# A change to a kernel

A Trainium2 kernel in raw Bass for eight cores. Each change is traced through the code before it is run; then its result is given, and at the end why.

## The inputs

From the reference program:

~~~python
kernel_name = 'mk_adj_resnorm_d2_adj_r2_c2de1d'
~~~

The reference program's inputs, by name, type and shape, before any split over the cores:

~~~text
x: float32 [128, 64, 512]
adj: float32 [64, 64]
L0_gnn_W_lang: float32 [512, 512]
L0_gnn_W_grav: float32 [512, 512]
L0_gnn_W_V: float32 [512, 512]
L0_gnn_W_O: float32 [512, 512]
L0_gnn_gate_logit: float32 []
L0_gnn_log_sigma: float32 []
L1_gnn_bias: float32 [512]
~~~

## The kernel

This version passes the check below. Parts that the changes do not touch are left out, as marked.

~~~python
from contextlib import ExitStack
import concourse.bass as bass
from concourse import mybir
CORES = 8
GRAPHS, NODES, DIM = 128, 64, 512
PART = 128
TOKENS = GRAPHS * NODES // CORES
BLOCK = 512
NB = TOKENS // BLOCK
TPB = BLOCK // PART
TILES = TOKENS // PART
DC = DIM // PART
SQUARE = 32
QUADRANTS = PART // SQUARE
WARM_UP = 8
SMALL_COLS = 2 * NODES + 2
EPS = 1e-8
LN_EPS = 1e-5
LANG, GRAV = 0, 1
# ... lines 20 to 26 stand in the diff
GRAV_STEPS = ("TURN_A TURN_B SUM_1 SUM_2 SUM_3 SUM_4 SUM_5 SUM_6 SUM_7 SUM WHOLE_A WHOLE DIAG SQ TURNED ROWS DIST MASKED "
              "DEG DEG_MAX DEG_INV FACTOR SCALED").split()
K_STEPS = "K_SUM K_TURNED".split()
def build(nc, x, xT, w_langT, w_gravT, w_v, w_oT, small, bias, out):
    fp32, fp32r = mybir.dt.float32, mybir.dt.float32r
    ALU, ACT, AX = mybir.AluOpType, mybir.ActivationFunctionType, mybir.AxisListType
    x_blk = x.rearrange("(s t p) d -> s p t d", t=TPB, p=PART)
    out_tile = out.rearrange("(t p) d -> t p d", p=PART)
    with ExitStack() as ctx:
        def sb(name, shape, dt=fp32):
            return ctx.enter_context(nc.sbuf_tensor(name, shape, dt))
        def sem(name):
            return ctx.enter_context(nc.semaphore(name))
# ... lines 40 to 46 stand in the diff
        lang_hi, lang_lo = split_pair("lang")
        grav_hi, grav_lo = split_pair("grav")
        v_hi, v_lo = split_pair("v")
        o_hi, o_lo = split_pair("o")
        hT_split = [split_pair(f"hT{b}") for b in range(NB)]
        hT_hi, hT_lo = [p[0] for p in hT_split], [p[1] for p in hT_split]
        M_hi, M_lo = lang_hi, lang_lo
        zT = sb("zT", [PART, DC, 2, 2, BLOCK], fp32r)
        y_hi = [zT[:, t // 2, t % 2, 0, :] for t in range(TILES)]
# ... lines 56 to 64 stand in the diff
        scale_turned = [sb(f"scale_turned{w}", [PART, TPB, SQUARE]) for w in range(2)]
        scale_cols = [sb(f"scale_cols{w}", [PART, TPB, NODES]) for w in range(2)]
        K = sb("K", [PART, TPB, NODES])
        K_turned = sb("K_turned", [PART, TPB, NODES])
        KT = sb("KT", [PART, TPB, PART])
# ... lines 70 to 86 stand in the diff
        scale = [sb(f"scale{w}", [PART, TPB]) for w in range(2)]
# ... lines 88 to 101 stand in the diff
                     for w in range(2) for p in range(2)]
        mix_bank = gram_bank + [ring[0][:, :], ring[1][:, :]] + gram_bank[:2]
        attend_bank = [ring[2][:, :], ring[3][:, :]]
        def fill_bank(n):
            if n in (DC, DC + 1):
                return gram_bank[2 + n - DC]
            if n >= Y_FILL:
                return ring[(n - Y_FILL) % 2][:, :]
            return ring[n % 4][:, :]
        def bank_before(n):
            earlier = [m for m in range(n) if m not in (DC, DC + 1) and m % 4 == n % 4]
# ... lines 113 to 120 left out
        bias_loaded = sem("bias_loaded")
        x_loaded = [sem(f"x_loaded{b}") for b in range(NB)]
        out_stored = sem("out_stored")
        lang_hi_ready = sem("lang_hi_ready")
        split_hi = sem("split_hi")
        split_lo = sem("split_lo")
        split_lo_pool = sem("split_lo_pool")
        exps_ready = sem("exps_ready")
        dve_setup = sem("dve_setup")
        pool_setup = sem("pool_setup")
        filled = sem("filled")
        taken_hi = sem("taken_hi")
        taken_lo = sem("taken_lo")
        gram_filled = sem("gram_filled")
        lang_step = sem("lang_step")
        grav_step = sem("grav_step")
        k_step = sem("k_step")
        scale_own = [sem(f"scale_own{w}") for w in range(2)]
        scale_off = [sem(f"scale_off{w}") for w in range(2)]
        rnorm_ready = sem("rnorm_ready")
        exp_ready = sem("exp_ready")
        kt_diag = sem("kt_diag")
        kt_off = sem("kt_off")
# ... lines 144 to 166 stand in the diff
            return 2 * b + w
        def lang_at(b, name):
            return len(LANG_STEPS) * b + LANG_STEPS.index(name) + 1
        def grav_at(b, name):
            return len(GRAV_STEPS) * b + GRAV_STEPS.index(name) + 1
        def k_at(b, name):
            return len(K_STEPS) * b + K_STEPS.index(name) + 1
        def low_square(q, m):
            dst = KT[q * SQUARE:(q + 1) * SQUARE, :, m * SQUARE:(m + 1) * SQUARE]
            src = K_turned[m * SQUARE:(m + 1) * SQUARE, :, q % 2 * SQUARE:(q % 2 + 1) * SQUARE]
            return dst, src
        def scale_square(w, q, m):
            dst = scale_cols[w][q * SQUARE:(q + 1) * SQUARE, :, m % 2 * SQUARE:(m % 2 + 1) * SQUARE]
            return dst, scale_turned[w][m * SQUARE:(m + 1) * SQUARE, :, :]
        block = ctx.enter_context(nc.Block())
        @block.sync
        def _(sp):
            for c in range(DC):
                rows = slice(c * PART, (c + 1) * PART)
                sp.dma_start(lang_raw[:, c, :], w_langT[rows, :]).then_inc(lang_loaded[c], 16)
                sp.dma_start(hT_raw0[:, c, :], xT[0, c]).then_inc(hT0_loaded[c], 16)
            for c in range(DC):
                sp.dma_start(grav_raw[:, c, :], w_gravT[c * PART:(c + 1) * PART, :]).then_inc(grav_loaded[c], 16)
# ... lines 190 to 205 stand in the diff
                else:
                    sp.wait_ge(out_ready, t + 1)
                sp.dma_start(out_tile[t], o[t]).then_inc(out_stored, 16)
            sp.wait_ge(out_stored, 16 * TILES)
        @block.tensor
        def _(pe):
            def three_pass(dst, terms, done):
                last = None
                for n, (a_hi, a_lo, b_hi, b_lo) in enumerate(terms):
                    pe.matmul(dst, a_hi, b_hi, start=n == 0, stop=False)
                    pe.matmul(dst, a_hi, b_lo, start=False, stop=False)
                    last = pe.matmul(dst, a_lo, b_hi, start=False, stop=n == len(terms) - 1)
                last.then_inc(done, 1)
            def z_fill(b, w, j):
                n = z_number(b, w, j)
                w_hi, w_lo = ((lang_hi, lang_lo), (grav_hi, grav_lo))[w]
                if n not in (DC, DC + 1):
                    pe.wait_ge(taken_lo, bank_before(n) + 1)
                sl = slice(j * PART, (j + 1) * PART)
                for k in range(DC):
                    if b == 0 and j == 0:
                        pe.wait_ge(split_lo, LANG_HT0 + k + 1)
                    if b == 1 and w == 0 and j == 0:
                        pe.wait_ge(split_lo_pool, k + 1)
                    pe.matmul(fill_bank(n), w_hi[:, k, sl], hT_hi[b][:, k, :], start=k == 0, stop=False)
                    pe.matmul(fill_bank(n), w_hi[:, k, sl], hT_lo[b][:, k, :], start=False, stop=False)
                    last = pe.matmul(fill_bank(n), w_lo[:, k, sl], hT_hi[b][:, k, :], start=False, stop=k == DC - 1)
                last.then_inc(filled, 1)
            def gram_fill(b, w):
                if b == 0 and w == GRAV:
                    pe.wait_ge(taken_lo, DC + 2)
                if b > 0 and w == LANG:
                    pe.wait_ge(lang_step, lang_at(b - 1, "WHOLE"))
                if b > 0 and w == GRAV:
                    pe.wait_ge(grav_step, grav_at(b - 1, "WHOLE"))
                for k in range(DC):
                    pe.wait_ge(taken_lo, z_number(b, w, k) + 1)
                    for t in range(TPB):
                        sl = slice(t * PART, (t + 1) * PART)
                        last = pe.matmul(gram[w][:, t, :, :], zT[:, k, w, 0, sl], zT[:, k, w, :, sl],
                                         start=k == 0 and t % 2 == 0, stop=k == DC - 1, skip_group_check=True)
                last.then_inc(gram_filled, 1)
            def m_fill(i):
                n = M_FILL + i
                pe.wait_ge(taken_lo, n - DC + 1)
                if i == 0:
                    pe.wait_ge(split_lo_pool, 3 * DC)
                sl = slice(i * PART, (i + 1) * PART)
                three_pass(fill_bank(n), [(v_hi[:, k, sl], v_lo[:, k, sl], o_hi[:, k, :], o_lo[:, k, :])
                                          for k in range(DC)], filled)
            def y_fill(t):
                n = Y_FILL + t
                if t >= 2:
                    pe.wait_ge(taken_lo, n - 1)
                b, sl = t // TPB, slice(t % TPB * PART, (t % TPB + 1) * PART)
                for c in range(DC):
                    if t == 0:
                        pe.wait_ge(taken_lo, M_FILL + max(c + 1, 2))
                    pe.matmul(fill_bank(n), hT_hi[b][:, c, sl], M_hi[:, c, :], start=c == 0, stop=False)
                    pe.matmul(fill_bank(n), hT_hi[b][:, c, sl], M_lo[:, c, :], start=False, stop=False)
                    last = pe.matmul(fill_bank(n), hT_lo[b][:, c, sl], M_hi[:, c, :], start=False, stop=c == DC - 1)
                last.then_inc(filled, 1)
# ... lines 268 to 298 stand in the diff
            for k in range(DC):
                pe.wait_ge(lang_hi_ready, k + 1)
                pe.wait_ge(split_hi, k + 1)
                for j in range(DC):
                    sl = slice(j * PART, (j + 1) * PART)
                    pe.matmul(fill_bank(j), lang_hi[:, k, sl], hT_hi[0][:, k, :], start=k == 0, stop=False)
                pe.wait_ge(split_lo, 2 * k + 2)
                for j in range(DC):
                    sl = slice(j * PART, (j + 1) * PART)
                    pe.matmul(fill_bank(j), lang_hi[:, k, sl], hT_lo[0][:, k, :], start=False, stop=False)
                    last = pe.matmul(fill_bank(j), lang_lo[:, k, sl], hT_hi[0][:, k, :], start=False, stop=k == DC - 1)
# ... lines 310 to 319 left out
            z_fill(1, LANG, 2)
            z_fill(1, LANG, 3)
            z_fill(1, GRAV, 0)
            gram_fill(1, LANG)
            z_fill(1, GRAV, 1)
            z_fill(1, GRAV, 2)
            z_fill(1, GRAV, 3)
            m_fill(0)
            gram_fill(1, GRAV)
            m_fill(1)
            m_fill(2)
# ... lines 331 to 354 stand in the diff
            mix(7)
        @block.scalar
        def _(act):
            def split(raw, hi, c, loaded):
                act.wait_ge(loaded, 16)
                act.activation(hi[:, c, :], raw[:, c, :], ACT.Copy).then_inc(split_hi, 1)
            def take(n, dst):
                act.wait_ge(filled, n + 1)
                act.activation(dst, fill_bank(n), ACT.Copy).then_inc(taken_hi, 1)
            def take_z(b, w, j):
                if b > 0 and j == 0:
                    act.wait_ge(gram_filled, gram_number(b - 1, w) + 1)
                take(z_number(b, w, j), zT[:, j, w, 0, :])
            def take_m(i):
                take(M_FILL + i, M_hi[:, i, :])
            def take_y(t):
                if t == 0:
                    act.wait_ge(gram_filled, 2 * NB)
                take(Y_FILL + t, y_hi[t])
            def scale_squares(b, w):
                if w == LANG:
                    act.wait_ge(lang_step, lang_at(b, "TURNED"))
                else:
                    act.wait_ge(grav_step, grav_at(b, "TURNED"))
                for q in range(QUADRANTS):
                    dst, src = scale_square(w, q, q)
                    act.activation(dst, src, ACT.Copy).then_inc(scale_own[w], 1)
            def exponentials(b):
                if b == 0:
                    act.wait_ge(dve_setup, NEG_C_DONE)
                act.wait_ge(grav_step, grav_at(b, "DIST"))
                act.activation(S[GRAV][:, :, :], S[GRAV][:, :, :], ACT.Exp, scale=neg_c[:, 0:1]).then_inc(exp_ready, 1)
            def kt_squares(b):
                if b > 0:
                    act.wait_ge(kt_lo_ready, b)
                act.wait_ge(k_step, k_at(b, "K_TURNED"))
                for q in range(QUADRANTS):
                    dst, src = low_square(q, q)
                    act.activation(dst, src, ACT.Copy).then_inc(kt_diag, 1)
            def kt_high(b):
# ... lines 395 to 411 stand in the diff
                split(grav_raw, grav_hi, c, grav_loaded[c])
            act.wait_ge(small_loaded, 16)
            act.activation(wtmp[:, 0:1], gate_in, ACT.Exp, scale=-1.0).then_inc(exps_ready, 1)
            act.activation(wtmp[:, 1:2], sigma_in, ACT.Exp, scale=-2.0).then_inc(exps_ready, 1)
            for j in range(DC):
                take_z(0, LANG, j)
            for c in range(DC):
                split(hT_raw1, hT_hi[1], c, hT1_loaded[c])
            take_z(0, GRAV, 0)
            split(v_raw, v_hi, 0, v_loaded[0])
            split(o_raw, o_hi, 0, o_loaded[0])
# ... lines 423 to 437 left out
            take_z(1, LANG, 3)
            take_z(1, GRAV, 0)
            kt_squares(0)
            kt_high(0)
            take_z(1, GRAV, 1)
            take_z(1, GRAV, 2)
            scale_squares(1, LANG)
            take_z(1, GRAV, 3)
            take_m(0)
            take_m(1)
            take_m(2)
# ... lines 449 to 481 stand in the diff
            out_tile_norm(6)
        @block.vector
        def _(dve):
            def split_lang(c):
                dve.wait_ge(lang_loaded[c], 16)
                dve.tensor_copy(lang_hi[:, c, :], lang_raw[:, c, :]).then_inc(lang_hi_ready, 1)
                dve.wait_ge(lang_hi_ready, c + 1)
                dve.tensor_tensor(lang_lo[:, c, :], lang_raw[:, c, :], lang_hi[:, c, :].bitcast(fp32), ALU.subtract)\
                    .then_inc(split_lo, 1)
            def split(raw, hi, lo, c, n):
                dve.wait_ge(split_hi, n)
                dve.tensor_tensor(lo[:, c, :], raw[:, c, :], hi[:, c, :].bitcast(fp32), ALU.subtract)\
                    .then_inc(split_lo, 1)
            def take(n, hi, lo):
                dve.wait_ge(taken_hi, n + 1)
                dve.tensor_tensor(lo, fill_bank(n), hi.bitcast(fp32), ALU.subtract).then_inc(taken_lo, 1)
            def take_z(b, w, j):
                take(z_number(b, w, j), zT[:, j, w, 0, :], zT[:, j, w, 1, :])
            def take_m(i):
                take(M_FILL + i, M_hi[:, i, :], M_lo[:, i, :])
            def take_y(t):
                take(Y_FILL + t, y_hi[t], y_lo[t])
            def gate_and_width():
                dve.wait_ge(exps_ready, 2)
                dve.tensor_scalar(wtmp[:, 2:3], wtmp[:, 0:1], 1.0, None, ALU.add).then_inc(dve_setup, 1)
                dve.tensor_scalar(neg_c[:, :], wtmp[:, 1:2], -0.5, None, ALU.mult).then_inc(dve_setup, 1)
# ... lines 508 to 510 left out
                dve.tensor_scalar(gain[:, 1:2], gain[:, 0:1], -1.0, 1.0, ALU.mult, ALU.add).then_inc(dve_setup, 1)
                dve.tensor_scalar(wtmp[:, 3:4], gain[:, 0:1], 0.0, None, ALU.add).then_inc(dve_setup, 1)
            eye_b = eye.unsqueeze(1).to_broadcast([PART, TPB, NODES])
            mask_t = mask[:, :].unsqueeze(1).to_broadcast([PART, TPB, NODES])
            def over_cols(v):
                return v[:, :].unsqueeze(2).to_broadcast([PART, TPB, NODES])
            step = [lang_step, grav_step]
            at = [lang_at, grav_at]
            def turn_gram(b, w):
                dve.wait_ge(gram_filled, gram_number(b, w) + 1)
                for g in range(2):
                    rows = slice(g * NODES, (g + 1) * NODES)
                    dve.transpose(turned[w][rows, :, :], gram[w][rows, :, 1, rows]).then_inc(step[w], 1)
            def sum_gram(b, w):
                dve.wait_ge(step[w], at[w](b, "TURN_B"))
                for q in range(QUADRANTS):
                    g, rows = q // 2, slice(q * SQUARE, (q + 1) * SQUARE)
                    for c in range(2):
                        mirror = slice((2 * g + c) * SQUARE, (2 * g + c + 1) * SQUARE)
                        cols, turned_cols = slice(c * SQUARE, (c + 1) * SQUARE), slice(
                            q % 2 * SQUARE, (q % 2 + 1) * SQUARE)
                        dve.tensor_tensor(S[w][rows, :, cols], gram[w][rows, :, 0, mirror],
                                          turned[w][mirror, :, turned_cols], ALU.add).then_inc(step[w], 1)
            def whole_gram(b, w):
                dve.wait_ge(step[w], at[w](b, "SUM"))
                for g in range(2):
                    rows = slice(g * NODES, (g + 1) * NODES)
                    dve.tensor_tensor(S[w][rows, :, :], gram[w][rows, :, 1, rows], S[w][rows, :, :], ALU.add)\
                        .then_inc(step[w], 1)
            def diagonal(b, w):
                if b == 0:
                    dve.wait_ge(small_loaded, 16)
                dve.wait_ge(step[w], at[w](b, "WHOLE"))
                dve.tensor_tensor(D[w][:, :, :], S[w][:, :, :], eye_b, ALU.mult).then_inc(step[w], 1)
            def squares(b, w):
                dve.wait_ge(step[w], at[w](b, "DIAG"))
                dve.reduce_sum(scale[w][:, :], D[w][:, :, :], AX.X).then_inc(step[w], 1)
            def turn_scale(b, w):
                dve.transpose(scale_turned[w][:, :, :], scale[w][:, :].unsqueeze(2).to_broadcast([PART, TPB, SQUARE]))\
                    .then_inc(step[w], 1)
            def column_factors(b, w):
                dve.wait_ge(step[w], at[w](b, "TURNED"))
                for q in range(QUADRANTS):
                    dst, src = scale_square(w, q, q ^ 1)
                    dve.tensor_copy(dst, src).then_inc(scale_off[w], 1)
# ... lines 556 to 558 left out
            def lang_squares_max(b):
                dve.wait_ge(lang_step, lang_at(b, "SQ"))
                dve.tensor_scalar(sq_max[:, :], scale[LANG][:, :], EPS * EPS, None, ALU.max).then_inc(lang_step, 1)
            def lang_positive(b):
                if b == 0:
                    dve.wait_ge(pool_setup, MASK_DONE)
                dve.wait_ge(lang_step, lang_at(b, "DIAG"))
                dve.scalar_tensor_tensor(S[LANG][:, :, :], S[LANG][:, :, :], 0.0, mask_t, ALU.max, ALU.mult)\
                    .then_inc(lang_step, 1)
# ... lines 568 to 570 left out
            def lang_rows(b):
                dve.wait_ge(lang_step, lang_at(b, "POSITIVE"))
                dve.tensor_tensor(S[LANG][:, :, :], S[LANG][:, :, :], over_cols(scale[LANG]), ALU.mult)\
                    .then_inc(lang_step, 1)
            def lang_cols(b):
                columns_ready(b, LANG)
                dve.wait_ge(lang_step, lang_at(b, "ROWS"))
                dve.tensor_tensor(S[LANG][:, :, :], S[LANG][:, :, :], scale_cols[LANG][:, :, :], ALU.mult)\
                    .then_inc(lang_step, 1)
            def grav_turn_squares(b):
                dve.wait_ge(grav_step, grav_at(b, "SQ"))
                turn_scale(b, GRAV)
            def grav_rows(b):
                dve.scalar_tensor_tensor(S[GRAV][:, :, :], S[GRAV][:, :, :], -2.0, over_cols(scale[GRAV]),
                                         ALU.mult, ALU.add).then_inc(grav_step, 1)
            def grav_distance(b):
                columns_ready(b, GRAV)
                dve.wait_ge(grav_step, grav_at(b, "ROWS"))
                dve.tensor_tensor(S[GRAV][:, :, :], scale_cols[GRAV][:, :, :], S[GRAV][:, :, :], ALU.add)\
                    .then_inc(grav_step, 1)
            def grav_masked(b):
                dve.wait_ge(exp_ready, b + 1)
                dve.scalar_tensor_tensor(S[GRAV][:, :, :], S[GRAV][:, :, :], 1.0, mask_t, ALU.min, ALU.mult)\
                    .then_inc(grav_step, 1)
# ... lines 595 to 597 left out
            def row_factors(b, w):
# ... lines 599 to 605 left out
                dve.tensor_scalar(deg[w][:, :], deg[w][:, :], gain[:, w:w + 1], None, ALU.mult).then_inc(step[w], 1)
            def scale_kernel(b, w):
                dve.wait_ge(step[w], at[w](b, "FACTOR"))
                dve.tensor_tensor(S[w][:, :, :], S[w][:, :, :], over_cols(deg[w]), ALU.mult).then_inc(step[w], 1)
            def sum_kernels(b):
                dve.wait_ge(lang_step, lang_at(b, "SCALED"))
                dve.wait_ge(grav_step, grav_at(b, "SCALED"))
                dve.tensor_tensor(K[:, :, :], S[LANG][:, :, :], S[GRAV][:, :, :], ALU.add).then_inc(k_step, 1)
            def turn_weights(b):
                dve.wait_ge(k_step, k_at(b, "K_SUM"))
                if b > 0:
                    dve.wait_ge(kt_diag, QUADRANTS * b)
                dve.transpose(K_turned[:, :, :], K[:, :, :]).then_inc(k_step, 1)
            def kt_squares(b):
                if b > 0:
                    dve.wait_ge(kt_hi_ready, b)
                dve.wait_ge(k_step, k_at(b, "K_TURNED"))
                for q in range(QUADRANTS):
                    dst, src = low_square(q, q ^ 1)
                    dve.tensor_copy(dst, src).then_inc(kt_off, 1)
            def kt_low(b):
# ... lines 627 to 640 stand in the diff
            def mean_variance(n, t):
# ... lines 642 to 660 stand in the diff
                                  ALU.subtract, ALU.mult).then_inc(out_ready_dve, 1)
            for c in range(DC):
                split_lang(c)
                split(hT_raw0, hT_hi[0], hT_lo[0], c, c + 1)
            for c in range(DC):
                split(grav_raw, grav_hi, grav_lo, c, HI_HT0 + c + 1)
            for j in range(DC):
                take_z(0, LANG, j)
            gate_and_width()
            take_z(0, GRAV, 0)
            take_z(0, GRAV, 1)
# ... lines 672 to 706 left out
            kt_squares(0)
            take_z(1, GRAV, 0)
            kt_low(0)
# ... lines 710 to 729 left out
            whole_gram(1, GRAV)
            take_m(1)
            diagonal(1, GRAV)
            squares(1, GRAV)
            grav_turn_squares(1)
            take_m(2)
            grav_rows(1)
            column_factors(1, GRAV)
            grav_distance(1)
            take_m(3)
            grav_masked(1)
# ... lines 741 to 794 stand in the diff
            mean_variance(1, 5)
            mix_sums(6)
            mean_variance(1, 6)
            mix_sums(7)
            mean_variance(1, 7)
            out_tile_norm(7)
        @block.gpsimd
        def _(pool):
            def split(raw, hi, lo, c, n):
                pool.wait_ge(split_hi, n + 1)
                pool.tensor_tensor(lo[:, c, :], raw[:, c, :], hi[:, c, :].bitcast(fp32), ALU.subtract)\
                    .then_inc(split_lo_pool, 1)
            def masks_and_mix_weights():
                pool.wait_ge(pool_setup, POOL_CONSTANTS)
                pool.wait_ge(small_loaded, 16)
                pool.tensor_tensor(mask[:, :], adj_in, eye, ALU.mult).then_inc(pool_setup, 1)
                pool.tensor_tensor(adj2[:, :], adj_in, adj_in, ALU.mult).then_inc(pool_setup, 1)
                pool.wait_ge(pool_setup, POOL_CONSTANTS + 2)
                pool.tensor_tensor(mask[:, :], adj_in, mask[:, :], ALU.subtract).then_inc(pool_setup, 1)
                for g in range(2):
# ... lines 815 to 836 stand in the diff
            def norm_factors(n, t):
                sl = slice(t, t + 1)
# ... lines 839 to 857 stand in the diff
            for c in range(DC):
                split(v_raw, v_hi, v_lo, c, HI_HT1 + 2 * c)
# ... lines 860 to 884 stand in the diff
            norm_factors(1, 6)
            norm_factors(1, 7)
def kernel(x, adj, L0_gnn_W_lang, L0_gnn_W_grav, L0_gnn_W_V, L0_gnn_W_O, L0_gnn_gate_logit,
           L0_gnn_log_sigma, L1_gnn_bias):
    import numpy as np
    import concourse.bacc as bacc
    from concourse.bass_utils import run_bass_kernel_spmd
    x = np.ascontiguousarray(x).reshape(CORES, TOKENS, DIM)
    xT = np.ascontiguousarray(x.reshape(CORES, NB, BLOCK, DC, PART).transpose(0, 1, 3, 4, 2))
    two = PART // NODES
    scalars = [np.full((PART, 1), np.asarray(v).reshape(()), dtype=np.float32)
               for v in (L0_gnn_gate_logit, L0_gnn_log_sigma)]
    shared = {
# ... lines 898 to 903 left out
        "bias": np.ascontiguousarray(L1_gnn_bias).reshape(1, DIM),
# ... lines 905 to 909 left out
    aps["out"] = nc.dram_tensor("out", (TOKENS, DIM), mybir.dt.float32, kind="ExternalOutput").ap()
    build(nc, **aps)
    res = run_bass_kernel_spmd(nc, arrays, core_ids=list(range(CORES)))
    return np.concatenate([res.results[c]["out"] for c in range(CORES)]).reshape(GRAPHS, NODES, DIM)
~~~

## The check

Each version is built for the chip and then run in the instruction-level simulator with its race detector on. The run must end, and the outputs must be finite and agree with the reference within bounds. A version can fail by a data race, a semaphore race, a deadlock, NaN or inf, wrong values, a read of memory that it has not written, or a refusal by the build. The simulator fills memory that was never written with NaN and refuses most reads of bytes that still belong to an earlier tile. The race detector takes semaphore waits and drains, with what follows from them, as order. Queue order serves between TensorE's matmuls and transposes, except in the row-tile case below; on another engine it does not order a compute instruction's write after an earlier compute instruction's read, whatever the distance. It also counts as data races, when nothing orders them, two engines on one PSUM bank and 32-partition quadrant, reads included; two matmuls from different row tiles of one tiling mode into one bank and quadrant; and two Pool instructions in which different Q7 cores both read or both write the same 16 partitions, the cores being counted from each operand's start partition. A wait on an engine's compute instruction covers its earlier compute instructions. Most reads of SBUF or PSUM bytes last written under another tensor's name are refused, padding included.

## Change 1, to the kernel above

~~~diff
--- before.py
+++ after.py
@@ -20,7 +20,6 @@
 Z_FILLS = 2 * DC
 M_FILL = NB * Z_FILLS
 Y_FILL = M_FILL + DC
-LOW_ON_DVE = 6
 OUT_ON_DVE = (7,)
 LANG_STEPS = ("TURN_A TURN_B SUM_1 SUM_2 SUM_3 SUM_4 SUM_5 SUM_6 SUM_7 SUM WHOLE_A WHOLE DIAG SQ SQ_MAX POSITIVE TURNED "
               "ROWS COLS DEG DEG_MAX DEG_INV FACTOR SCALED").split()
@@ -40,7 +39,7 @@
         stage = [sb(f"stage{n}", [PART, DC, DIM]) for n in range(4)]
         lang_raw, hT_raw0, grav_raw, hT_raw1 = stage
         v_raw, o_raw = lang_raw, hT_raw0
-        r_blk = [grav_raw, hT_raw1]
+        x_in = [grav_raw, hT_raw1]
         o_blk = [v_raw, o_raw]
         def split_pair(name):
             return sb(f"{name}_hi", [PART, DC, DIM], fp32r), sb(f"{name}_lo", [PART, DC, DIM], fp32r)
@@ -56,9 +55,8 @@
         y_lo = [zT[:, t // 2, t % 2, 1, :] for t in range(TILES)]
         h1_hi = [(v_hi, v_lo)[t // TPB][:, t % TPB, :] for t in range(TILES)]
         h1_lo = [(o_hi, o_lo)[t // TPB][:, t % TPB, :] for t in range(TILES)]
-        r = [r_blk[t // TPB][:, t % TPB, :] for t in range(TILES)]
+        x_tile = [x_in[t // TPB][:, t % TPB, :] for t in range(TILES)]
         o = [o_blk[t // TPB][:, t % TPB, :] for t in range(TILES)]
-        h1_late = [sb(f"h1_late{t}", [PART, DIM]) for t in range(LOW_ON_DVE, TILES)]
         turned = [sb(f"turned{w}", [PART, TPB, NODES]) for w in range(2)]
         S = [sb(f"S{w}", [PART, TPB, NODES]) for w in range(2)]
         D = [sb(f"D{w}", [PART, TPB, NODES]) for w in range(2)]
@@ -70,17 +68,14 @@
         KT_hi = [sb(f"KT_hi{b}", [PART, TPB, PART], fp32r) for b in range(NB)]
         KT_lo = [sb(f"KT_lo{b}", [PART, TPB, PART], fp32r) for b in range(NB)]
         W1 = sb("W1", [PART, PART])
-        W1_hi = sb("W1_hi", [PART, PART], fp32r)
-        W1_lo = sb("W1_lo", [PART, PART], fp32r)
+        W1_hi = sb("W1_hi", [PART, TILES, PART], fp32r)
+        W1_lo = sb("W1_lo", [PART, TILES, PART], fp32r)
         small_in = sb("small_in", [PART, SMALL_COLS])
         eye, adj_in = small_in[:, 0:NODES], small_in[:, NODES:2 * NODES]
         gate_in, sigma_in = small_in[:, 2 * NODES:2 * NODES + 1], small_in[:, 2 * NODES + 1:SMALL_COLS]
         adj2 = sb("adj2", [PART, NODES])
         mask = sb("mask", [PART, NODES])
         bias_b = sb("bias_b", [PART, DIM])
-        bias_hi = sb("bias_hi", [PART, DIM], fp32r)
-        bias_rows = sb("bias_rows", [PART, DIM], fp32r)
-        ones = sb("ones", [PART, PART], fp32r)
         gain = sb("gain", [PART, 2])
         wtmp = sb("wtmp", [PART, 4])
         neg_c = sb("neg_c", [PART, 1])
@@ -88,14 +83,12 @@
         sq_max = sb("sq_max", [PART, TPB])
         deg = [sb(f"deg{w}", [PART, TPB]) for w in range(2)]
         minus_half = sb("minus_half", [PART, TPB])
-        minus_one = sb("minus_one", [PART, 1])
-        ln_eps = sb("ln_eps", [PART, 1])
         st = [sb(f"st{n}", [PART, TILES, 6]) for n in range(2)]
         mv = [sb(f"mv{n}", [PART, TILES, 2]) for n in range(2)]
         var_e = [sb(f"var_e{n}", [PART, TILES]) for n in range(2)]
         neg_m = [sb(f"neg_m{n}", [PART, TILES]) for n in range(2)]
         rstd = [sb(f"rstd{n}", [PART, TILES]) for n in range(2)]
-        shift = [sb(f"shift{n}", [PART, TILES]) for n in range(2)]
+        shift = sb("shift", [PART, TILES])
         ring = [ctx.enter_context(nc.psum_tensor(f"ring{b}", [PART, BLOCK], fp32)) for b in range(4)]
         gram = [ctx.enter_context(nc.psum_tensor(f"gram{w}", [PART, TPB, 2, PART], fp32)) for w in range(2)]
         gram_bank = [gram[w][:, 2 * p:2 * p + 2, :, :].rearrange("p t l n -> p (t l n)")
@@ -144,23 +137,23 @@
         kt_hi_ready = sem("kt_hi_ready")
         kt_lo_ready = sem("kt_lo_ready")
         attend_filled = sem("attend_filled")
-        residual_done = sem("residual_done")
+        x_seeded = sem("x_seeded")
+        bias_seeded = sem("bias_seeded")
         sums = [sem(f"sums{n}") for n in range(2)]
         moments = [sem(f"moments{n}") for n in range(2)]
         late = [sem(f"late{n}") for n in range(2)]
         ln_step = [sem(f"ln_step{n}") for n in range(2)]
         h1_hi_ready = sem("h1_hi_ready")
-        h1_full = sem("h1_full")
-        h1_full_dve = sem("h1_full_dve")
-        h1_lo_pool = sem("h1_lo_pool")
-        h1_lo_dve = sem("h1_lo_dve")
+        h1_lo_ready = sem("h1_lo_ready")
+        w1_hi_ready = sem("w1_hi_ready")
+        w1_lo_ready = sem("w1_lo_ready")
         mix_filled = sem("mix_filled")
         out_ready = sem("out_ready")
         out_ready_dve = sem("out_ready_dve")
         LANG_HT0, GRAV_SPLIT = 2 * DC, 3 * DC
         HI_HT0, HI_GRAV, HI_HT1 = DC, 2 * DC, 3 * DC
         NEG_C_DONE, SCALARS_DONE = 2, 5
-        POOL_CONSTANTS, MASK_DONE, POOL_SETUP_DONE = 7, 10, 17
+        POOL_CONSTANTS, MASK_DONE, W1_DONE = 3, 6, 8
         def z_number(b, w, j):
             return b * Z_FILLS + w * DC + j
         def gram_number(b, w):
@@ -190,16 +183,15 @@
             sp.dma_start(small_in[:, :], small).then_inc(small_loaded, 16)
             for c in range(DC):
                 sp.dma_start(hT_raw1[:, c, :], xT[1, c]).then_inc(hT1_loaded[c], 16)
-            for row in (0, SQUARE):
-                sp.dma_start(bias_b[row:row + 1, :], bias).then_inc(bias_loaded, 16)
             sp.wait_ge(split_lo, LANG_HT0)
             for c in range(DC):
                 sp.dma_start(v_raw[:, c, :], w_v[c * PART:(c + 1) * PART, :]).then_inc(v_loaded[c], 16)
                 sp.dma_start(o_raw[:, c, :], w_oT[c * PART:(c + 1) * PART, :]).then_inc(o_loaded[c], 16)
             sp.wait_ge(split_lo, GRAV_SPLIT)
-            sp.dma_start(r_blk[0][:, :, :], x_blk[0]).then_inc(x_loaded[0], 16)
+            sp.dma_start(x_in[0][:, :, :], x_blk[0]).then_inc(x_loaded[0], 16)
+            sp.dma_start(bias_b[:, :], bias.to_broadcast([PART, DIM])).then_inc(bias_loaded, 16)
             sp.wait_ge(split_lo_pool, DC)
-            sp.dma_start(r_blk[1][:, :, :], x_blk[1]).then_inc(x_loaded[1], 16)
+            sp.dma_start(x_in[1][:, :, :], x_blk[1]).then_inc(x_loaded[1], 16)
             for t in range(TILES):
                 if t in OUT_ON_DVE:
                     sp.wait_ge(out_ready_dve, OUT_ON_DVE.index(t) + 1)
@@ -268,31 +260,21 @@
             def attend(t):
                 pe.wait_ge(kt_lo_ready, t // TPB + 1)
                 pe.wait_ge(taken_lo, Y_FILL + t + 1)
-                if t == 0:
-                    pe.wait_ge(taken_lo, M_FILL + DC)
-                if t >= 2:
-                    pe.wait_ge(residual_done, t - 1)
-                b, c = t // TPB, t % TPB
-                three_pass(attend_bank[t % 2], [(KT_hi[b][:, c, :], KT_lo[b][:, c, :], y_hi[t], y_lo[t])],
-                           attend_filled)
+                pe.wait_ge(x_seeded, t + 1)
+                b, c, dst = t // TPB, t % TPB, attend_bank[t % 2]
+                pe.matmul(dst, KT_hi[b][:, c, :], y_hi[t], start=False, stop=False, skip_group_check=True)
+                pe.matmul(dst, KT_hi[b][:, c, :], y_lo[t], start=False, stop=False, skip_group_check=True)
+                pe.matmul(dst, KT_lo[b][:, c, :], y_hi[t], start=False, stop=True, skip_group_check=True)\
+                    .then_inc(attend_filled, 1)
             def mix(t):
                 dst = mix_bank[t]
-                if t == 0:
-                    pe.wait_ge(pool_setup, POOL_SETUP_DONE)
-                    pe.wait_ge(lang_step, lang_at(1, "WHOLE"))
-                    pe.wait_ge(grav_step, grav_at(1, "WHOLE"))
-                if t in (4, 5):
-                    pe.wait_ge(taken_lo, Y_FILL + t + 3)
-                if t >= 6:
-                    pe.wait_ge(out_ready, t - 5)
-                pe.matmul(dst, ones[:, :], bias_rows[:, :], start=True, stop=False)
-                if t < LOW_ON_DVE:
-                    pe.wait_ge(h1_lo_pool, t + 1)
-                else:
-                    pe.wait_ge(h1_lo_dve, t - LOW_ON_DVE + 1)
-                pe.matmul(dst, W1_hi[:, :], h1_hi[t], start=False, stop=False)
-                pe.matmul(dst, W1_lo[:, :], h1_hi[t], start=False, stop=False)
-                pe.matmul(dst, W1_hi[:, :], h1_lo[t], start=False, stop=True).then_inc(mix_filled, 1)
+                pe.wait_ge(bias_seeded, t + 1)
+                pe.wait_ge(w1_lo_ready, t + 1)
+                pe.wait_ge(h1_lo_ready, t + 1)
+                pe.matmul(dst, W1_hi[:, t, :], h1_hi[t], start=False, stop=False, skip_group_check=True)
+                pe.matmul(dst, W1_lo[:, t, :], h1_hi[t], start=False, stop=False, skip_group_check=True)
+                pe.matmul(dst, W1_hi[:, t, :], h1_lo[t], start=False, stop=True, skip_group_check=True)\
+                    .then_inc(mix_filled, 1)
             pe.wait_ge(pool_setup, 1)
             for n in range(WARM_UP):
                 pe.matmul(ring[0][:, 0:PART], KT[:, 0, :], KT[:, 0, :], start=True, stop=True)
@@ -331,24 +313,24 @@
             m_fill(3)
             y_fill(0)
             y_fill(1)
+            attend(0)
             y_fill(2)
-            attend(0)
             attend(1)
             y_fill(3)
             attend(2)
+            mix(0)
             y_fill(4)
             attend(3)
+            mix(1)
             y_fill(5)
             attend(4)
-            mix(0)
+            mix(2)
             y_fill(6)
             attend(5)
-            mix(1)
             y_fill(7)
             attend(6)
-            mix(2)
+            mix(3)
             attend(7)
-            mix(3)
             mix(4)
             mix(5)
             mix(6)
@@ -395,17 +377,38 @@
                 act.wait_ge(kt_diag, QUADRANTS * (b + 1))
                 act.wait_ge(kt_off, QUADRANTS * (b + 1))
                 act.activation(KT_hi[b][:, :, :], KT[:, :, :], ACT.Copy).then_inc(kt_hi_ready, 1)
-            def norm(n, t, dst, src, done):
-                act.activation(dst, src, ACT.Identity, bias=shift[n][:, t:t + 1],
-                               scale=rstd[n][:, t:t + 1]).then_inc(done, 1)
+            def seed_x(t):
+                if t % TPB == 0:
+                    act.wait_ge(x_loaded[t // TPB], 16)
+                if t < 2:
+                    act.wait_ge(taken_lo, M_FILL + DC - 2 + t + 1)
+                else:
+                    act.wait_ge(h1_lo_ready, t - 1)
+                act.activation(attend_bank[t % 2], x_tile[t], ACT.Copy).then_inc(x_seeded, 1)
+            def seed_bias(t):
+                if t == 0:
+                    act.wait_ge(bias_loaded, 16)
+                    act.wait_ge(lang_step, lang_at(1, "WHOLE"))
+                elif t == 2:
+                    act.wait_ge(grav_step, grav_at(1, "WHOLE"))
+                elif t in (4, 5):
+                    act.wait_ge(taken_lo, Y_FILL + t + 3)
+                elif t >= 6:
+                    act.wait_ge(out_ready, t - 5)
+                act.activation(mix_bank[t], bias_b[:, :], ACT.Copy).then_inc(bias_seeded, 1)
             def h1_high(t):
-                act.wait_ge(ln_step[0], 2 * (t + 1))
-                norm(0, t, h1_hi[t], r[t], h1_hi_ready)
-            def h1_whole(t):
-                norm(0, t, r[t], r[t], h1_full)
+                act.wait_ge(late[0], 2 * t + 1)
+                act.activation(h1_hi[t], attend_bank[t % 2], ACT.Identity, bias=neg_m[0][:, t:t + 1])\
+                    .then_inc(h1_hi_ready, 1)
+            def w1_high(t):
+                if t == 0:
+                    act.wait_ge(pool_setup, W1_DONE)
+                act.wait_ge(ln_step[0], t + 1)
+                act.activation(W1_hi[:, t, :], W1[:, :], ACT.Copy, scale=rstd[0][:, t:t + 1]).then_inc(w1_hi_ready, 1)
             def out_tile_norm(t):
                 act.wait_ge(ln_step[1], 2 * (t + 1))
-                norm(1, t, o[t], mix_bank[t], out_ready)
+                act.activation(o[t], mix_bank[t], ACT.Identity, bias=shift[:, t:t + 1],
+                               scale=rstd[1][:, t:t + 1]).then_inc(out_ready, 1)
             for c in range(DC):
                 split(hT_raw0, hT_hi[0], c, hT0_loaded[c])
             for c in range(DC):
@@ -449,33 +452,51 @@
             scale_squares(1, GRAV)
             take_m(3)
             exponentials(1)
+            seed_x(0)
+            seed_x(1)
+            seed_bias(0)
+            seed_bias(1)
+            kt_squares(1)
+            seed_bias(2)
+            seed_bias(3)
+            kt_high(1)
             take_y(0)
             take_y(1)
-            kt_squares(1)
-            kt_high(1)
+            h1_high(0)
+            w1_high(0)
             take_y(2)
+            seed_x(2)
+            h1_high(1)
+            w1_high(1)
             take_y(3)
-            h1_high(0)
-            h1_whole(0)
-            h1_high(1)
+            seed_x(3)
+            h1_high(2)
+            w1_high(2)
             take_y(4)
-            h1_whole(1)
-            h1_high(2)
+            seed_x(4)
+            h1_high(3)
+            w1_high(3)
+            out_tile_norm(0)
             take_y(5)
-            h1_whole(2)
-            h1_high(3)
-            h1_whole(3)
+            seed_x(5)
+            h1_high(4)
+            w1_high(4)
+            out_tile_norm(1)
             take_y(6)
-            h1_high(4)
-            h1_whole(4)
-            out_tile_norm(0)
+            seed_x(6)
+            seed_bias(4)
             h1_high(5)
+            w1_high(5)
+            out_tile_norm(2)
             take_y(7)
-            h1_whole(5)
-            out_tile_norm(1)
+            seed_x(7)
+            seed_bias(5)
+            seed_bias(6)
+            seed_bias(7)
             h1_high(6)
-            out_tile_norm(2)
+            w1_high(6)
             h1_high(7)
+            w1_high(7)
             out_tile_norm(3)
             out_tile_norm(4)
             out_tile_norm(5)
@@ -627,14 +648,9 @@
                 dve.wait_ge(kt_hi_ready, b + 1)
                 dve.tensor_tensor(KT_lo[b][:, :, :], KT[:, :, :], KT_hi[b][:, :, :].bitcast(fp32), ALU.subtract)\
                     .then_inc(kt_lo_ready, 1)
-            def residual(t):
-                if t % TPB == 0:
-                    dve.wait_ge(x_loaded[t // TPB], 16)
+            def residual_sums(t):
                 dve.wait_ge(attend_filled, t + 1)
-                dve.tensor_tensor(r[t], attend_bank[t % 2], r[t], ALU.add).then_inc(residual_done, 1)
-            def residual_sums(t):
-                dve.wait_ge(residual_done, t + 1)
-                dve.bn_stats(st[0][:, t, :], r[t]).then_inc(sums[0], 1)
+                dve.bn_stats(st[0][:, t, :], attend_bank[t % 2]).then_inc(sums[0], 1)
             def mix_sums(t):
                 dve.wait_ge(mix_filled, t + 1)
                 dve.bn_stats(st[1][:, t, :], mix_bank[t]).then_inc(sums[1], 1)
@@ -642,19 +658,18 @@
                 dve.wait_ge(sums[n], t + 1)
                 dve.bn_aggr(mv[n][:, t, :], st[n][:, t, :]).then_inc(moments[n], 1)
                 dve.wait_ge(moments[n], t + 1)
+                dve.tensor_scalar(neg_m[n][:, t:t + 1], mv[n][:, t, 0:1], -1.0, None, ALU.mult)\
+                    .then_inc(late[n], 1)
                 dve.tensor_scalar(var_e[n][:, t:t + 1], mv[n][:, t, 1:2], LN_EPS, None, ALU.add)\
                     .then_inc(late[n], 1)
-                dve.tensor_scalar(neg_m[n][:, t:t + 1], mv[n][:, t, 0:1], -1.0, None, ALU.mult)\
-                    .then_inc(late[n], 1)
-            def h1_whole(t):
-                dve.wait_ge(ln_step[0], 2 * (t + 1))
-                dve.tensor_scalar(h1_late[t - LOW_ON_DVE][:, :], r[t], rstd[0][:, t:t + 1], shift[0][:, t:t + 1],
-                                  ALU.mult, ALU.add).then_inc(h1_full_dve, 1)
             def h1_low(t):
                 dve.wait_ge(h1_hi_ready, t + 1)
-                dve.wait_ge(h1_full_dve, t - LOW_ON_DVE + 1)
-                dve.tensor_tensor(h1_lo[t], h1_late[t - LOW_ON_DVE][:, :], h1_hi[t].bitcast(fp32), ALU.subtract)\
-                    .then_inc(h1_lo_dve, 1)
+                dve.scalar_tensor_tensor(h1_lo[t], attend_bank[t % 2], neg_m[0][:, t:t + 1], h1_hi[t].bitcast(fp32),
+                                         ALU.add, ALU.subtract).then_inc(h1_lo_ready, 1)
+            def w1_low(t):
+                dve.wait_ge(w1_hi_ready, t + 1)
+                dve.scalar_tensor_tensor(W1_lo[:, t, :], W1[:, :], rstd[0][:, t:t + 1], W1_hi[:, t, :].bitcast(fp32),
+                                         ALU.mult, ALU.subtract).then_inc(w1_lo_ready, 1)
             def out_tile_norm(t):
                 dve.wait_ge(ln_step[1], 2 * t + 1)
                 dve.tensor_scalar(o[t], mix_bank[t], mv[1][:, t, 0:1], rstd[1][:, t:t + 1],
@@ -741,54 +756,58 @@
             degrees(1, GRAV)
             row_factors(1, GRAV)
             scale_kernel(1, GRAV)
-            take_y(0)
             sum_kernels(1)
             turn_weights(1)
             kt_squares(1)
+            kt_low(1)
+            take_y(0)
             take_y(1)
-            kt_low(1)
+            residual_sums(0)
+            mean_variance(0, 0)
             take_y(2)
-            residual(0)
-            residual_sums(0)
-            residual(1)
-            mean_variance(0, 0)
+            h1_low(0)
+            w1_low(0)
+            residual_sums(1)
+            mean_variance(0, 1)
             take_y(3)
-            residual_sums(1)
-            residual(2)
-            mean_variance(0, 1)
+            h1_low(1)
+            w1_low(1)
             residual_sums(2)
+            mean_variance(0, 2)
             take_y(4)
-            mean_variance(0, 2)
-            residual(3)
+            h1_low(2)
+            w1_low(2)
+            mix_sums(0)
+            mean_variance(1, 0)
             residual_sums(3)
+            mean_variance(0, 3)
             take_y(5)
-            mean_variance(0, 3)
-            residual(4)
+            h1_low(3)
+            w1_low(3)
+            mix_sums(1)
+            mean_variance(1, 1)
             residual_sums(4)
-            mix_sums(0)
             mean_variance(0, 4)
             take_y(6)
-            mean_variance(1, 0)
-            residual(5)
+            h1_low(4)
+            w1_low(4)
+            mix_sums(2)
+            mean_variance(1, 2)
             residual_sums(5)
-            mix_sums(1)
             mean_variance(0, 5)
+            h1_low(5)
             take_y(7)
-            mean_variance(1, 1)
-            residual(6)
+            w1_low(5)
             residual_sums(6)
-            mix_sums(2)
             mean_variance(0, 6)
-            residual(7)
-            residual_sums(7)
-            mean_variance(1, 2)
-            mean_variance(0, 7)
-            h1_whole(6)
             mix_sums(3)
             h1_low(6)
-            h1_whole(7)
+            residual_sums(7)
+            mean_variance(0, 7)
             mean_variance(1, 3)
+            w1_low(6)
             h1_low(7)
+            w1_low(7)
             mix_sums(4)
             mean_variance(1, 4)
             mix_sums(5)
@@ -815,22 +834,7 @@
                     rows = slice(g * NODES, (g + 1) * NODES)
                     pool.wait_ge(pool_setup, POOL_CONSTANTS + 3 + g)
                     pool.tensor_tensor(W1[rows, rows], adj2[rows, :], eye[rows, :], ALU.add).then_inc(pool_setup, 1)
-                pool.wait_ge(pool_setup, POOL_CONSTANTS + 5)
-                pool.tensor_copy(W1_hi[:, :], W1[:, :]).then_inc(pool_setup, 1)
-                pool.wait_ge(pool_setup, POOL_CONSTANTS + 6)
-                pool.tensor_tensor(W1_lo[:, :], W1[:, :], W1_hi[:, :].bitcast(fp32), ALU.subtract)\
-                    .then_inc(pool_setup, 1)
-            def bias_terms():
-                low = slice(SQUARE, SQUARE + 1)
-                pool.wait_ge(bias_loaded, 32)
-                pool.wait_ge(split_lo_pool, 3 * DC)
-                pool.tensor_copy(bias_rows[0:1, :], bias_b[0:1, :]).then_inc(pool_setup, 1)
-                pool.wait_ge(pool_setup, POOL_CONSTANTS + 8)
-                pool.tensor_copy(bias_hi[low, :], bias_b[low, :]).then_inc(pool_setup, 1)
-                pool.wait_ge(pool_setup, POOL_CONSTANTS + 9)
-                pool.tensor_tensor(bias_rows[low, :], bias_b[low, :], bias_hi[low, :].bitcast(fp32), ALU.subtract)\
-                    .then_inc(pool_setup, 1)
-                pool.wait_ge(pool_setup, POOL_SETUP_DONE)
+                pool.wait_ge(pool_setup, W1_DONE)
             def inverse_norms(b):
                 pool.wait_ge(lang_step, lang_at(b, "SQ_MAX"))
                 pool.tensor_tensor(scale[LANG][:, :], sq_max[:, :], minus_half[:, :], ALU.pow).then_inc(rnorm_ready, 1)
@@ -839,19 +843,12 @@
                 pool.wait_ge(late[n], 2 * t + 2)
                 pool.tensor_tensor(rstd[n][:, sl], var_e[n][:, sl], minus_half[:, 0:1], ALU.pow)\
                     .then_inc(ln_step[n], 1)
-                pool.wait_ge(ln_step[n], 2 * t + 1)
-                pool.tensor_tensor(shift[n][:, sl], neg_m[n][:, sl], rstd[n][:, sl], ALU.mult).then_inc(ln_step[n], 1)
-            def h1_low(t):
-                pool.wait_ge(h1_hi_ready, t + 1)
-                pool.wait_ge(h1_full, t + 1)
-                pool.tensor_tensor(h1_lo[t], r[t], h1_hi[t].bitcast(fp32), ALU.subtract).then_inc(h1_lo_pool, 1)
+                if n == 1:
+                    pool.wait_ge(ln_step[n], 2 * t + 1)
+                    pool.tensor_tensor(shift[:, sl], neg_m[n][:, sl], rstd[n][:, sl], ALU.mult).then_inc(ln_step[n], 1)
             pool.memset(KT[:, :, :], 0.0).then_inc(pool_setup, 1)
             pool.memset(W1[:, :], 0.0).then_inc(pool_setup, 1)
             pool.memset(minus_half[:, :], -0.5).then_inc(pool_setup, 1)
-            pool.memset(bias_rows[:, :].bitcast(fp32), 0.0).then_inc(pool_setup, 1)
-            pool.memset(ones[:, :].bitcast(fp32), 1.0).then_inc(pool_setup, 1)
-            pool.memset(ln_eps[:, :], LN_EPS).then_inc(pool_setup, 1)
-            pool.memset(minus_one[:, :], -1.0).then_inc(pool_setup, 1)
             masks_and_mix_weights()
             for c in range(DC):
                 split(hT_raw1, hT_hi[1], hT_lo[1], c, HI_GRAV + c)
@@ -860,25 +857,18 @@
                 split(o_raw, o_hi, o_lo, c, HI_HT1 + 2 * c + 1)
                 if c == 1:
                     inverse_norms(0)
-            bias_terms()
             inverse_norms(1)
             norm_factors(0, 0)
-            h1_low(0)
             norm_factors(0, 1)
             norm_factors(0, 2)
-            h1_low(1)
+            norm_factors(1, 0)
             norm_factors(0, 3)
-            h1_low(2)
+            norm_factors(1, 1)
             norm_factors(0, 4)
-            h1_low(3)
-            norm_factors(1, 0)
+            norm_factors(1, 2)
             norm_factors(0, 5)
-            h1_low(4)
-            norm_factors(1, 1)
             norm_factors(0, 6)
-            h1_low(5)
             norm_factors(0, 7)
-            norm_factors(1, 2)
             norm_factors(1, 3)
             norm_factors(1, 4)
             norm_factors(1, 5)
~~~

### Trace

1. Hunks, in the diff's order.
 - Constants: `LOW_ON_DVE` goes.
 - Buffers: `r_blk`/`r` become `x_in`/`x_tile` (stage2 and stage3); `h1_late`, `bias_hi`, `bias_rows`, `ones`, `minus_one`, `ln_eps` go; `W1_hi`/`W1_lo` grow to [128, 8, 128]; `shift` is one tensor.
 - Semaphores: `x_seeded`, `bias_seeded`, `h1_lo_ready`, `w1_hi_ready`, `w1_lo_ready` replace the residual and h1 ones; Pool constants become 3, 6, 8.
 - SP: one broadcast DMA of `bias_b`.
 - PE: `attend` and `mix` accumulate with `start=False` onto seeded banks; new order.
 - ACT: `seed_x`, `seed_bias`, `h1_high` from PSUM, `w1_high`; new order.
 - DVE: `residual_sums` reads PSUM; `neg_m` precedes `var_e`; `h1_low`, `w1_low`; new order.
 - Pool: bias terms, h1_low and W1 splits go; `shift` only for n = 1.

2. Space. `W1_hi` and `W1_lo` each go from 512 to 4096 bytes, +7168. Removed: `h1_late` 4096, `bias_hi` and `bias_rows` 4096, `ones` 512, plus small ones. The total shrinks.

3. Are the written-bits set under the seeds in `attend_bank`? NB = 2, Z_FILLS = 8, M_FILL = 16, Y_FILL = 20. The last fills of ring[2] and ring[3] are n = 18 and 19, `m_fill(2)` and `m_fill(3)`, each 128 partitions by 512 columns. Y fills use `ring[(n - Y_FILL) % 2]`, so nothing later in ring[2..3] has a start. The Trainium skill (PSUM) says a ScalarE write leaves the bits alone, and a matmul without `first_mm` adds where the bit is set. All bits are set, so x is added. All later attends keep them set.

4. And under `mix_bank`? Banks 0 to 3 are the gram banks. `start=k == 0 and t % 2 == 0` clears a 2 KiB bank at the even t, which sets 256 columns; the odd t sets the other 256. After `gram_fill(1, w)` all 512 columns are set on all quadrants. Mix 4 and 5 use ring[0..1], left fully set by y_fill(6) and y_fill(7). Mix 6 and 7 reuse gram banks 0 and 1 with no start in between. The warning that a non-zero seed is unsafe concerns clear bits; none is clear here.

5. Is a seed written over unread data? `seed_x(0)` waits `taken_lo` 16+4-2+0+1 = 19, the take of n = 18; `seed_x(1)` waits 20, the take of n = 19. For t = 2 it waits `h1_lo_ready` 1, and `h1_low(0)` follows `h1_hi_ready`, so ACT's own earlier read, DVE's bn_stats and PE's writes are all behind it. t = 7 waits 6, i.e. `h1_low(5)`. For bias, t = 0 and 1 wait lang WHOLE, t = 2 and 3 grav WHOLE, the last gram reads. t = 4 waits `taken_lo` Y_FILL+7, the take of y 6; t = 5 Y_FILL+8. t = 6 waits `out_ready` 1 and t = 7 waits 2, after out tiles 0 and 1. These close.

6. Can two engines be in one attend bank? For tile t: ACT seeds, `x_seeded` t+1, PE adds, `attend_filled` t+1, DVE bn_stats, `sums`, `moments`, `late[0]` 2t+1, ACT `h1_high`, `h1_hi_ready`, DVE `h1_low`, `h1_lo_ready`, ACT `seed_x(t+2)`. A single chain, with no overlap. In mix banks: `bias_seeded`, PE, `mix_filled`, bn_stats, Pool, out norm. Also a chain.

7. Does `late[0]` at 2t+1 mean `neg_m`? mean_variance now writes `neg_m` first, then `var_e`; calls for n = 0 run t = 0 to 7. One engine increments, and DVE is a FIFO. Pool waits 2t+2 for both. `w1_high` waits `ln_step[0]` t+1, matching one increment per tile; n = 1 still makes two, and `out_tile_norm` waits 2(t+1).

8. Pool counts: memsets KT, W1, minus_half give 3; mask 4, adj2 5, mask 6 = MASK_DONE; W1 halves 7 and 8 = W1_DONE. KT is still first, so PE's wait for 1 holds. `minus_half` is covered by the wait for 3.

9. Buffers reused. `h1_hi` is v_hi/v_lo, read by `m_fill`; `h1_high(0)` depends on `attend_filled`, later in PE order than `m_fill(3)`. `h1_lo` in o_hi/o_lo is behind that. x lands in stage2 after `split_lo` 12 and in stage3 after `split_lo_pool` 4, and `seed_x` waits `x_loaded[0]` at t = 0 and `[1]` at t = 4. `bias_b` is filled on all 128 partitions by one DMA, 16 on `bias_loaded`, and a source may repeat. No byte is read before it is written.

10. Operands. `h1_low` has one PSUM tensor, a [P,1] scalar and an SBUF tensor; `w1_low` has two SBUF tensors starting at partition 0. ACT writes fp32 to PSUM. `W1_hi` uses Copy with a pointer scale: the Trainium skill (ScalarE tables) says that bias and scale may be immediates or per-partition SBUF pointers, though it notes special operand handling for Copy without spelling it out. This is the least certain operand; nothing printed refuses it.

11. Arithmetic. h1_hi + h1_lo is r minus mean. Stationary `W1[k, m] * rstd[k]` scales contraction row k, which is the token, so the product equals W1 applied to the normalised rows. The three cross terms are kept, and the bias row is added on every partition.

12. Deadlock, first trips. `take_m(3)` precedes `grav_masked(1)`, so ACT passes its x seeds; `kt_squares(1)` and `kt_low(1)` on DVE come before `take_y(0)`, and ACT runs `kt_high(1)` before it too. PE y_fill(0), y_fill(1) and attend(0) need takes 0 and 1 at most. DVE does sums 0 and moments 0; ACT `h1_high(0)`, `w1_high(0)` (Pool norm 0,0), then `take_y(2)`; DVE `take_y(2)`, `h1_low(0)`; ACT `seed_x(2)` gets `h1_lo_ready` 1.

13. Middle trip. DVE `take_y(5)` needs ACT past `seed_x(4)` (h1_lo 3, done), `w1_high(3)` (Pool norm(1,0) then (0,3), both fed before) and out 0; PE mix(1) has w1_lo 2, then y_fill(5). Then sums 4 need attend(4), seeded. Closes.

14. Last trips. `h1_low(5)` needs `h1_high(5)`, behind `seed_bias(4)` and DVE's already issued `take_y(6)`. `take_y(7)` needs `w1_high(5)` and out 2, fed by norms (1,2) and (0,5). `seed_x(7)` waits h1_lo 6, issued. `h1_low(6)` is behind `seed_bias(5..7)`, all met. attend(7) follows mix(3), which has w1_lo 4. `w1_low(7)` needs norm(0,7), ahead of (1,3) in Pool. out 3 then frees the tail, and mix(6), mix(7) have their seeds. No cycle.

15. Weighing. The riskiest access is a non-zero ScalarE seed under `start=False`; the full fills of `m_fill(2..3)`, `gram_fill(1, w)` and y_fill(6..7) leave every bit set and close it. Copy's pointer scale is a small residue, as are the left-out lines. The forecast is a pass.

Verdict before the run: it passes the check (chance of passing: 85 in 100).

### Result

The version passed the check.

## Why change 1 passed

A near version failed with a data race:

~~~text
RaceCondition: Serialization hazard (Pool instruction with Q7 core 0 reading SBUF partitions 64-79 then Pool instruction with Q7 core 4 reading SBUF partitions 64-79): the earlier instruction is Pool instruction #13 and engine Pool is only synchronized with Pool instructions through #12 when the current instruction issues; two Q7 cores both reading, or both writing, the same 16 SBUF partitions at the same time can corrupt data and hang the Pool engine (seen on trn2 hardware). Make the Pool engine wait for the earlier instruction's completion before it issues the current one.
Earlier instruction:
[cut]
~~~

From that version to this one:

~~~diff
--- before.py
+++ after.py
@@ -835,4 +835,5 @@
                     pool.wait_ge(pool_setup, POOL_CONSTANTS + 3 + g)
                     pool.tensor_tensor(W1[rows, rows], adj2[rows, :], eye[rows, :], ALU.add).then_inc(pool_setup, 1)
+                pool.wait_ge(pool_setup, W1_DONE)
             def inverse_norms(b):
                 pool.wait_ge(lang_step, lang_at(b, "SQ_MAX"))
~~~

The place most easily broken is the second half of the W1 loop on Pool. For g = 1, `rows` is 64 to 127, so the operands of `pool.tensor_tensor(W1[rows, rows], adj2[rows, :], eye[rows, :], ALU.add)` start at partition 64. Cores are counted from that start, so core 0 reads 64-79.

The next Pool compute is the first `split(hT_raw1, hT_hi[1], hT_lo[1], c, HI_GRAV + c)`. Its operands start at 0, so core 4 reads 64-79. Its own wait, on `split_hi` 9, says nothing about the W1 add.

Before the change, `pool.wait_ge(pool_setup, POOL_CONSTANTS + 5)` ahead of the `W1_hi` copy separated the two kinds of operand. The change deletes that copy with its wait, and `pool.wait_ge(pool_setup, W1_DONE)` replaces it: three memsets, three mask steps and two W1 adds make 8.

The near version lacks only that line. Its message names core 0 and core 4 reading 64-79. Pool #13 is the second W1 add, which fits the message. The rule, two Q7 cores reading the same 16 partitions, comes from the message. The Trainium skill (GPSIMD) adds that consecutive Pool instructions are no barrier between cores.

The trace in hindsight. The forecast was right, but the trace missed the riskiest place. Step 8 counted "W1 halves 7 and 8 = W1_DONE" without asking which Q7 cores read partitions 64-127, and neither it nor step 1 named the added Pool wait. Step 15 instead called the ScalarE seed the riskiest access; steps 3 and 4 close that soundly from the full fills. The pass settles, for the checker, step 10's open doubt about Copy with a pointer scale, and the left-out lines in step 15. It settles nothing about the chip.

To carry over. When a change deletes Pool instructions together with their waits, pair each remaining Pool instruction with its new neighbour and with any earlier one that no wait or drain covers, count Q7 cores from each operand's start partition, and keep a completion wait or an explicit drain where a start-64 operand meets a start-0 one and different cores both read or both write the same 16 partitions.
